# A change to a kernel

A Trainium2 kernel in Tile for eight cores. Each change is traced through the code before it is run; then its result is given, and at the end why.

## The inputs

From the reference program:

~~~python
kernel_name = 'mk_flamingo_gated_d1_seqx_r4_7b7fe6'
~~~

The reference program's inputs, by name, type and shape, before any split over the cores:

~~~text
x: bfloat16 [2, 1024, 256]
ctx_768: bfloat16 [2, 154, 192]
g_xattn: bfloat16 [1]
g_ffn: bfloat16 [1]
L0_xattn_Wq: bfloat16 [256, 1024]
L0_xattn_Wk: bfloat16 [192, 1024]
L0_xattn_Wv: bfloat16 [192, 1024]
L0_xattn_Wo: bfloat16 [1024, 256]
L0_xattn_bo: bfloat16 [256]
L0_ffn_ln_gamma: bfloat16 [256]
L0_ffn_ln_beta: bfloat16 [256]
L0_ffn_router_w: bfloat16 [8, 256]
L0_ffn_gate_up_w: bfloat16 [8, 1024, 256]
L0_ffn_down_w: bfloat16 [8, 256, 512]
~~~

## The kernel

This version passes the check below.

~~~python
import math
from concourse import bass, dve_ops, mybir
from concourse.replica_groups import get_cc_xor_peer_info
from concourse.masks import make_identity, make_upper_triangular
AF = mybir.ActivationFunctionType
ALU = mybir.AluOpType
AX = mybir.AxisListType
BF = mybir.dt.bfloat16
F32 = mybir.dt.float32
I32 = mybir.dt.int32
ET = mybir.EngineType
CAP = 128.0
GROUPS = [list(range(8))]
CORES = ("core_a", "core_b", "hbm")
def input_shard_spec():
    return {
        "x": ("core_a", ("core_b", "hbm"), None),
        "ctx_768": ("core_a", None, None),
        "L0_ffn_gate_up_w": (None, CORES, None),
        "L0_ffn_down_w": (None, CORES, None),
    }
def kernel(tc, ins, outs):
    nc = tc.nc
    out = outs[0]
    pe, act, dve, pool = nc.tensor, nc.scalar, nc.vector, nc.gpsimd
    with tc.sbuf_pool(name="sb", bufs=1) as sb, tc.sbuf_pool(name="wk", bufs=2) as wk, \
            tc.psum_pool(name="ps", bufs=1) as ps:
        def bank(dt=F32):
            return ps.tile([128, 512 if dt == F32 else 1024], dt, name="ps_a", tag="a", bufs=7)
        def half(dt=F32):
            return ps.tile([128, 256 if dt == F32 else 512], dt, name="ps_h", tag="a", bufs=7)
        x_sb = sb.tile([128, 2, 256], BF, name="x_sb")
        c_sb = sb.tile([77, 2, 192], BF, name="c_sb")
        wq = sb.tile([128, 2, 1024], BF, name="wq")
        wkk = sb.tile([96, 2, 1024], BF, name="wkk")
        wv = sb.tile([96, 2, 1024], BF, name="wv")
        wo = sb.tile([128, 8, 256], BF, name="wo")
        wg = sb.tile([128, 8, 256], BF, name="wg")
        wd = sb.tile([128, 2, 512], BF, name="wd")
        rw = sb.tile([8, 256], BF, name="rw")
        bob = sb.tile([128, 256], BF, name="bob")
        gab = sb.tile([128, 256], BF, name="gab")
        beb = sb.tile([128, 256], BF, name="beb")
        gg = sb.tile([128, 2], BF, name="gg")
        def row(name, n):
            return ins[name][:].rearrange("(o d) -> o d", o=1).to_broadcast([128, n])
        nc.sync.dma_start(out=x_sb[:], in_=ins["x"][0].rearrange("(t p) d -> p t d", p=128))
        nc.scalar.dma_start(out=c_sb[:], in_=ins["ctx_768"][0].rearrange("(c p) d -> p c d", p=77))
        nc.sync.dma_start(out=wkk[:], in_=ins["L0_xattn_Wk"][:, :].rearrange("(c p) d -> p c d", p=96))
        nc.scalar.dma_start(out=wq[:], in_=ins["L0_xattn_Wq"][:, :].rearrange("(c p) d -> p c d", p=128))
        nc.sync.dma_start(out=wg[:], in_=ins["L0_ffn_gate_up_w"][:, :, :].rearrange("e f d -> f e d"))
        nc.scalar.dma_start(out=wv[:], in_=ins["L0_xattn_Wv"][:, :].rearrange("(c p) d -> p c d", p=96))
        nc.sync.dma_start(out=wd[:], in_=ins["L0_ffn_down_w"][:, :, :].rearrange("(b e) d f -> (e d) b f", b=2))
        nc.sync.dma_start(out=wo[:], in_=ins["L0_xattn_Wo"][:, :].rearrange("(c p) d -> p c d", p=128))
        nc.sync.dma_start(out=gg[:, 0:1], in_=row("g_xattn", 1))
        nc.sync.dma_start(out=gg[:, 1:2], in_=row("g_ffn", 1))
        nc.sync.dma_start(out=bob[:], in_=row("L0_xattn_bo", 256))
        nc.sync.dma_start(out=rw[:], in_=ins["L0_ffn_router_w"][:, :])
        nc.sync.dma_start(out=gab[:], in_=row("L0_ffn_ln_gamma", 256))
        nc.sync.dma_start(out=beb[:], in_=row("L0_ffn_ln_beta", 256))
        weights = sb.tile([128, 4, 8, 2, 384], BF, name="weights")
        every = [weights[:, q] for q in range(4)]
        sent = [sb.tile([128, 2, 384], BF, name=f"sent{q}") for q in range(4)]
        mine = sb.tile([128, 2, 256], BF, name="mine")
        gat = [sb.tile([128, 2, 256], BF, name=f"gat{t}") for t in range(1, 8)]
        of = out[:, :, :].rearrange("b (r t p) d -> (b r) p t d", r=4, t=2, p=128)
        cm = tc.collective(replica_groups=GROUPS, sems=11,
                           shared_outs=[e[:] for e in every] + [g[:] for g in gat])
        with cm as cc, tc.manual_schedule(engines={ET.PE, ET.Activation, ET.DVE, ET.Pool}):
            warm = sb.tile([128, 512], BF, name="warm")
            dve.memset(warm[:], 0.0)
            wact = sb.tile([128, 1], F32, name="wact")
            act.activation(wact[:], warm[:, 0:1], AF.Exp)
            ident = sb.tile([128, 128], BF, name="ident")
            make_identity(nc, ident[:])
            mhalf = sb.tile([128, 2], F32, name="mhalf")
            dve.memset(mhalf[:], -0.5)
            ctxT = sb.tile([96, 2, 160], BF, name="ctxT")
            dve.memset(ctxT[:, :, 154:160], 0.0)
            kT = sb.tile([128, 8, 160], BF, name="kT")
            dve.memset(kT[:, :, 154:160], 0.0)
            vA = sb.tile([128, 16, 65], BF, name="vA")
            dve.memset(vA[:, :, 64:65], 1.0)
            vR = sb.tile([128, 4, 65], BF, name="vR")
            dve.memset(vR[:, :, 64:65], 0.0)
            for j in range(4):
                dve.memset(vR[32 * j:32 * j + 26, :, 64:65], 1.0)
            onec = sb.tile([128, 1], BF, name="onec")
            dve.memset(onec[:], 1.0)
            fourc = sb.tile([128, 1], BF, name="fourc")
            dve.memset(fourc[:], 4.0)
            top2 = sb.tile([128, 2, 8], F32, name="top2")
            dve.memset(top2[:], 3e38)
            def busy(n):
                wm = bank()
                for i in range(n):
                    pe.matmul(wm[:], warm[:, 0:128], warm[:], start=True, stop=True)
            busy(6)
            st = sb.tile([128, 2, 6], F32, name="st0")
            mv = sb.tile([128, 2, 2], F32, name="mv0")
            for t in range(2):
                dve.bn_stats(out=st[:, t, :], in_=x_sb[:, t, :])
            for t in range(2):
                dve.bn_aggr(out=mv[:, t, :], in_=st[:, t, :])
            ve = sb.tile([128, 2], F32, name="ve0")
            dve.tensor_scalar(out=ve[:], in0=mv[:, :, 1], scalar1=1e-5, scalar2=None, op0=ALU.add)
            rs = sb.tile([128, 2], F32, name="rs0")
            pool.tensor_tensor(out=rs[:], in0=ve[:], in1=mhalf[:], op=ALU.pow)
            tp = half(BF)
            for c in range(2):
                for k in range(2):
                    pe.transpose(tp[0:96, k * 256 + c * 78:k * 256 + c * 78 + 77],
                                 c_sb[:, c, k * 96:(k + 1) * 96], ident[0:77, 0:77])
            for c in range(2):
                dve.tensor_copy(
                    out=ctxT[:, :, c * 77:c * 77 + 77],
                    in_=tp[0:96, 0:512].rearrange("p (k n) -> p k n", k=2)[:, :, c * 78:c * 78 + 77])
            busy(1)
            upper = sb.tile([128, 128], BF, name="upper")
            make_upper_triangular(nc, upper[:], val=1.0, diag=True)
            iota_f = sb.tile([128, 128], BF, name="iota_f")
            iota_i = sb.tile([128, 128], I32, name="iota_i")
            pool.iota(iota_i[:], pattern=[[1, 128]], base=1, channel_multiplier=0)
            pool.tensor_copy(out=iota_f[:], in_=iota_i[:])
            iota_p = sb.tile([128, 1], F32, name="iota_p")
            iota_j = sb.tile([128, 1], I32, name="iota_j")
            pool.iota(iota_j[:], pattern=[[1, 1]], base=1, channel_multiplier=1)
            pool.tensor_copy(out=iota_p[:], in_=iota_j[:])
            NH = 3
            xe_sb, hd_sb = [], []
            for i in range(NH):
                xe_sb.append(sb.tile([128, 2, 128], BF, name=f"xe{i}"))
                hd_sb.append(sb.tile([128, 128, 4], BF, name=f"hd{i}"))
                pool.memset(hd_sb[i][:], 0.0)
            def project_k(g):
                p_ = bank()
                n = min(3, 8 - 3 * g)
                for i in range(n):
                    p = 3 * g + i
                    for k in range(2):
                        pe.matmul(p_[:, i * 154:(i + 1) * 154], wkk[:, k, p * 128:(p + 1) * 128],
                                  ctxT[:, k, 0:154], start=(k == 0), stop=(k == 1))
                act.activation(kT[:, 3 * g:3 * g + n, 0:154],
                               p_[:, 0:n * 154].rearrange("p (a n) -> p a n", a=n), AF.Copy)
            xnT = sb.tile([128, 2, 256], BF, name="xnT")
            xn = sb.tile([128, 2, 256], BF, name="xn")
            qT = sb.tile([128, 8, 256], BF, name="qT")
            def project_q(t, g, on_act):
                ts = slice(t * 128, (t + 1) * 128)
                p_ = bank()
                for i in range(4):
                    p = 4 * g + i
                    for k in range(2):
                        pe.matmul(p_[:, i * 128:(i + 1) * 128], wq[:, k, p * 128:(p + 1) * 128],
                                  xnT[:, k, ts], start=(k == 0), stop=(k == 1))
                dst, src = qT[:, 4 * g:4 * g + 4, ts], p_[:].rearrange("p (a n) -> p a n", a=4)
                if on_act:
                    act.activation(dst, src, AF.Copy, scale=0.125)
                else:
                    dve.tensor_scalar(out=dst, in0=src, scalar1=0.125, scalar2=None, op0=ALU.mult)
            def project_v(hf):
                p_ = bank()
                for k in range(2):
                    pe.matmul(p_[:], ctxT[:, k, 0:128], wv[:, k, hf * 512:(hf + 1) * 512],
                              start=(k == 0), stop=(k == 1))
                dve.tensor_copy(out=vA[:, hf * 8:hf * 8 + 8, 0:64], in_=p_[:].rearrange("p (h c) -> p h c", h=8))
            def project_rest():
                p_ = bank()
                for hf in range(2):
                    for j in range(4):
                        c0 = hf * 512 + j * 128
                        for k in range(2):
                            pe.matmul(p_[32 * j:32 * j + 32, hf * 128:hf * 128 + 128], ctxT[:, k, 128:160],
                                      wv[:, k, c0:c0 + 128], start=(k == 0), stop=(k == 1))
                dve.tensor_copy(out=vR[:, :, 0:64], in_=p_[:, 0:256].rearrange("p (a c) -> p a c", a=4))
            def flip_gate_up(q, on_act):
                tp = half(BF)
                for i in range(2):
                    for k in range(2):
                        pe.transpose(tp[:, (2 * i + k) * 128:(2 * i + k + 1) * 128],
                                     wg[:, 2 * q + i, k * 128:(k + 1) * 128], ident[:])
                dst, src = sent[q][:, :, 0:256], tp[:, 0:512].rearrange("p (e n) -> p e n", e=2)
                if on_act:
                    act.activation(dst, src, AF.Copy)
                else:
                    dve.tensor_copy(out=dst, in_=src)
            def flip_down(b, on_act):
                tp = half(BF)
                for j in range(4):
                    pe.transpose(tp[:, j * 128:(j + 1) * 128], wd[:, b, j * 128:(j + 1) * 128], ident[:])
                tv = tp[:, 0:512].rearrange("p (j e d) -> p e j d", j=4, e=4)
                for q in range(2):
                    dst = sent[2 * b + q][:, :, 256:384].rearrange("p e (j d) -> p e j d", j=4)
                    if on_act:
                        act.activation(dst, tv[:, 2 * q:2 * q + 2], AF.Copy)
                    else:
                        dve.tensor_copy(out=dst, in_=tv[:, 2 * q:2 * q + 2])
            def send_weights(q):
                n = cc.remote_dma_broadcast_einops(every[q][:], sent[q][:], remote_sem=cc.sems[q],
                                                   repeat="R p e f -> S p R e f")
                cc.wait_inc(cc.sems[q], n, acquire=[every[q][:]])
            PTs = [sb.tile([128, 2, 2, 4, 128], BF, name=f"PT{t}") for t in range(2)]
            PRs = [sb.tile([128, 2, 2, 128], BF, name=f"PR{t}") for t in range(2)]
            def scores_rest(t):
                ts = slice(t * 128, (t + 1) * 128)
                R = [bank() for _ in range(2)]
                for p in range(8):
                    j, g2 = p % 4, p // 4
                    for s in range(2):
                        pe.matmul(R[s][32 * j:32 * j + 32, g2 * 128:(g2 + 1) * 128],
                                  kT[64 * s:64 * s + 64, p, 128:160], qT[64 * s:64 * s + 64, p, ts],
                                  start=True, stop=True)
                for s in range(2):
                    act.activation(PRs[t][:, s].rearrange("p a n -> p (a n)"), R[s][:, 0:256], AF.Exp)
            def scores(t, g2):
                ts = slice(t * 128, (t + 1) * 128)
                S = [bank() for _ in range(2)]
                for i in range(4):
                    p = 4 * g2 + i
                    for s in range(2):
                        pe.matmul(S[s][:, i * 128:(i + 1) * 128], kT[64 * s:64 * s + 64, p, 0:128],
                                  qT[64 * s:64 * s + 64, p, ts], start=True, stop=True)
                for s in range(2):
                    act.activation(PTs[t][:, g2, s].rearrange("p a n -> p (a n)"), S[s][:], AF.Exp)
            tg = sb.tile([128, 2], F32, name="tg")
            rT = sb.tile([128, 2, 8], BF, name="rT")
            xb = sb.tile([128, 2, 256], F32, name="xb")
            lb = sb.tile([128, 8], F32, name="lb")
            beT = sb.tile([128, 256], BF, name="beT")
            def small_vectors():
                tp = half(BF)
                for k in range(2):
                    pe.transpose(tp[:, k * 16:k * 16 + 8], rw[:, k * 128:(k + 1) * 128], ident[0:8, 0:8])
                tpv = tp[:, 0:32].rearrange("p (k n) -> p k n", k=2)
                dve.tensor_copy(out=rT[:], in_=tpv[:, :, 0:8])
                tp = half(BF)
                for k in range(2):
                    pe.transpose(tp[:, k * 128:(k + 1) * 128], beb[:, k * 128:(k + 1) * 128], ident[:])
                act.activation(beT[:], tp[:, 0:256], AF.Copy)
            def router_bias():
                B = half()
                for k in range(2):
                    pe.matmul(B[:, 0:8], beT[:, k * 128:(k + 1) * 128], rT[:, k, :], start=(k == 0), stop=(k == 1))
                act.activation(lb[:], B[:, 0:8], AF.Copy)
            bt = sb.tile([128, 256], F32, name="bt")
            def add_bias():
                pool.tensor_scalar(out=bt[:], in0=bob[:], scalar1=tg[:, 0:1], scalar2=None, op0=ALU.mult)
                for t in range(2):
                    pool.tensor_tensor(out=xb[:, t, :], in0=bt[:], in1=x_sb[:, t, :], op=ALU.add)
            x1s = [sb.tile([128, 256], F32, name=f"x1_{t}") for t in range(2)]
            ons = [sb.tile([128, 16, 64], BF, name=f"on{t}") for t in range(2)]
            oTs = [sb.tile([128, 8, 128], BF, name=f"oT{t}") for t in range(2)]
            rcs = sb.tile([128, 2, 16], F32, name="rcs")
            def attend(t):
                on, oT, rc = ons[t], oTs[t], rcs[:, t]
                onf = on[:].rearrange("p h c -> p (h c)")
                on5 = on[:].rearrange("p (g j s) c -> p g j s c", g=2, j=4)
                for j in range(4):
                    O = bank()
                    for i in range(4):
                        g, s = divmod(i, 2)
                        pe.matmul(O[:, i * 65:i * 65 + 65], PTs[t][:, g, s, j, :], vA[:, 8 * g + 2 * j + s, :],
                                  start=(i == 0), stop=False, skip_group_check=True)
                    for i in range(4):
                        g, s = divmod(i, 2)
                        pe.matmul(O[:, i * 65:i * 65 + 65], PRs[t][32 * j:32 * j + 32, s, g, :],
                                  vR[32 * j:32 * j + 32, i, :], start=False, stop=(i == 3), skip_group_check=True)
                    yield
                    Ov = O[:, 0:260].rearrange("p (g s c) -> p g s c", g=2, s=2)
                    dve.reciprocal(out=rc[:, 4 * j:4 * j + 4].rearrange("p (g s) -> p g s", g=2), in_=Ov[:, :, :, 64])
                    if t == 1 and j % 2 == 0:
                        for i in range(4):
                            act.activation(on5[:, i // 2, j, i % 2], O[:, i * 65:i * 65 + 64], AF.Copy,
                                           scale=rc[:, 4 * j + i:4 * j + i + 1])
                        yield
                        continue
                    dve.tensor_tensor(out=on5[:, :, j], in0=Ov[:, :, :, 0:64],
                                      in1=rc[:, 4 * j:4 * j + 4].rearrange("p (g s) -> p g s", g=2)[:, :, :, None]
                                      .to_broadcast([128, 2, 2, 64]), op=ALU.mult)
                    yield
                for hf in range(2):
                    tp = half(BF)
                    for c in range(4):
                        c4 = 4 * hf + c
                        pe.transpose(tp[:, c * 128:(c + 1) * 128], onf[:, c4 * 128:(c4 + 1) * 128], ident[:])
                    if t == 1 and hf == 1:
                        act.activation(oT[:, 4 * hf:4 * hf + 4].rearrange("p a n -> p (a n)"), tp[:, 0:512], AF.Copy)
                    else:
                        dve.tensor_copy(out=oT[:, 4 * hf:4 * hf + 4].rearrange("p a n -> p (a n)"), in_=tp[:, 0:512])
                    yield
            xf = sb.tile([128, 2, 256], BF, name="xf")
            xg = sb.tile([128, 2, 256], BF, name="xg")
            xgT = sb.tile([128, 2, 256], BF, name="xgT")
            xz = sb.tile([128, 2, 256], F32, name="xz")
            ss = sb.tile([128, 2], F32, name="ss")
            sq = sb.tile([128, 256], BF, name="sq")
            ve1 = sb.tile([128, 2, 2], F32, name="ve1")
            rr = sb.tile([128, 2, 2], F32, name="rr")
            su = sb.tile([128, 2], F32, name="su")
            lc = sb.tile([128, 2, 8], F32, name="lc")
            top = sb.tile([128, 2, 8], F32, name="top")
            nm = sb.tile([128, 2], F32, name="nm")
            ex = sb.tile([128, 2, 8], F32, name="ex")
            sm = sb.tile([128, 2], F32, name="sm")
            rest = sb.tile([128, 2, 8], F32, name="rest")
            mask = sb.tile([128, 2, 8], BF, name="mask")
            pos = sb.tile([128, 2, 8], F32, name="pos")
            posb = sb.tile([128, 2, 8], BF, name="posb")
            pr = sb.tile([128, 2, 8], F32, name="pr")
            cnt = sb.tile([1, 16], I32, name="cnt")
            cn2 = sb.tile([1, 16], I32, name="cn2")
            fl2 = sb.tile([1, 1], I32, name="fl2")
            over = sb.tile([1, 1], I32, name="over")
            ST = sb.tile([128, 2, 8, 128], BF, name="ST")
            flat = "p t e -> p (t e)"
            def now(eng, ins_of):
                return ins_of()
            Ws = {}
            def project_out(t, do):
                for c in range(8):
                    do(pe, lambda: pe.matmul(Ws[t][:, 0:256], oTs[t][:, c, :], wo[:, c, :], start=(c == 0), stop=(c == 7)))
            tps, Ls = {}, {}
            def residual(t):
                dve.scalar_tensor_tensor(out=x1s[t][:], in0=Ws[t][:, 0:256], scalar=tg[:, 0:1], in1=xb[:, t, :],
                                         op0=ALU.mult, op1=ALU.add, accum_out=su[:, t:t + 1])
            def mean(t):
                dve.tensor_scalar(out=su[:, t:t + 1], in0=su[:, t:t + 1], scalar1=-1.0 / 256, scalar2=None, op0=ALU.mult)
            def centre(t):
                dve.scalar_tensor_tensor(out=xg[:, t], in0=x1s[t][:], scalar=su[:, t:t + 1], in1=gab[:],
                                         op0=ALU.add, op1=ALU.mult)
                act.activation(sq[:], x1s[t][:], AF.Square, bias=su[:, t:t + 1], accum_out=ss[:, t:t + 1])
            def flip_x(t):
                tps[t] = half(BF)
                for k in range(2):
                    pe.transpose(tps[t][:, k * 128:(k + 1) * 128], xg[:, t, k * 128:(k + 1) * 128], ident[:])
            def flipped_x(t):
                dve.tensor_copy(out=xgT[:, t], in_=tps[t][:, 0:256])
            def rescale(t):
                dve.tensor_scalar(out=ve1[:, t, 1:2], in0=ss[:, t:t + 1], scalar1=(1.0 + 1e-5) / 256, scalar2=1e-10,
                                  op0=ALU.mult, op1=ALU.add)
                dve.tensor_scalar(out=ve1[:, t, 0:1], in0=ss[:, t:t + 1], scalar1=1.0 / 256, scalar2=1e-5,
                                  op0=ALU.mult, op1=ALU.add)
                pool.tensor_tensor(out=rr[:, t, 1:2], in0=ve1[:, t, 1:2], in1=mhalf[:, 0:1], op=ALU.pow)
            def rescale_skip():
                pool.tensor_tensor(out=rr[:, :, 0], in0=ve1[:, :, 0], in1=mhalf[:], op=ALU.pow)
            def route(t):
                Ls[t] = L = half()
                for k in range(2):
                    pe.matmul(L[:, 0:8], xgT[:, t, k * 128:(k + 1) * 128], rT[:, k, :], start=(k == 0), stop=(k == 1))
            flag = sb.tile([1, 1], I32, name="flag")
            def check_range():
                cl = wk.tile([128, 32], F32, name="cl")
                gd = wk.tile([128, 32], BF, name="gd")
                rcf = rcs[:].rearrange("p t h -> p (t h)")
                dve.tensor_scalar(out=cl[:], in0=rcf, scalar1=1e-30, scalar2=1e20, op0=ALU.max, op1=ALU.min)
                dve.tensor_tensor(out=gd[:], in0=cl[:], in1=rcf, op=ALU.is_equal)
                yield
                F = half()
                pe.matmul(F[0:1, 0:32], onec[:], gd[:], start=True, stop=True)
                yield
                dve.tensor_reduce(out=flag[:], in_=F[0:1, 0:32], axis=AX.X, op=ALU.min)
                yield
            vR2 = sb.tile([32, 2, 4, 2, 65], BF, name="vR2")
            sP = sb.tile([128, 2, 160], BF, name="sP")
            sT = sb.tile([128, 2, 128], BF, name="sT")
            sR = sb.tile([32, 2, 128], BF, name="sR")
            qp = sb.tile([128, 128], BF, name="qp")
            kp = sb.tile([128, 154], BF, name="kp")
            vp = sb.tile([128, 2, 65], BF, name="vp")
            vrp = sb.tile([32, 2, 65], BF, name="vrp")
            sm3 = sb.tile([128, 6], F32, name="sm3")
            def attend_less_max(t):
                ts = slice(t * 128, (t + 1) * 128)
                for j in range(4):
                    dve.tensor_copy(out=vR2[:, :, j], in_=vR[32 * j:32 * j + 32].rearrange("p (g s) c -> p g s c", g=2))
                vRf = vR2[:].rearrange("p g j s c -> p (g j s) c")
                with tc.For_i(0, 8) as p:
                    S = [bank(), bank()]
                    O = half()
                    tp = half(BF)
                    dve.tensor_copy(out=qp[:], in_=qT[:, bass.ds(p, 1), ts].rearrange("p a n -> p (a n)"))
                    dve.tensor_copy(out=kp[:], in_=kT[:, bass.ds(p, 1), 0:154].rearrange("p a n -> p (a n)"))
                    dve.tensor_copy(out=vp[:], in_=vA[:, bass.ds(p * 2, 2), :])
                    dve.tensor_copy(out=vrp[:], in_=vRf[:, bass.ds(p * 2, 2), :])
                    for s in range(2):
                        pe.matmul(S[s][:, 0:154], qp[64 * s:64 * s + 64, :], kp[64 * s:64 * s + 64, :],
                                  start=True, stop=True)
                    for s in range(2):
                        dve.tensor_reduce(out=sm3[:, s:s + 1], axis=AX.X, op=ALU.max, in_=S[s][:, 0:154])
                    dve.tensor_scalar(out=sm3[:, 2:4], in0=sm3[:, 0:2], scalar1=-1.0, scalar2=None, op0=ALU.mult)
                    for s in range(2):
                        act.activation(sP[:, s, 0:154], S[s][:, 0:154], AF.Exp, bias=sm3[:, 2 + s:3 + s])
                        pe.transpose(tp[:, s * 256:s * 256 + 128], sP[:, s, 0:128], ident[:])
                        pe.transpose(tp[0:26, s * 256 + 128:s * 256 + 256], sP[:, s, 128:154], ident[:])
                        dve.tensor_copy(out=sT[:, s], in_=tp[:, s * 256:s * 256 + 128])
                        dve.tensor_copy(out=sR[0:26, s], in_=tp[0:26, s * 256 + 128:s * 256 + 256])
                        o = O[:, 65 * s:65 * s + 65]
                        pe.matmul(o, sT[:, s], vp[:, s, :], start=True, stop=False)
                        pe.matmul(o, sR[0:26, s], vrp[0:26, s, :], start=False, stop=True)
                    ov = O[:, 0:130].rearrange("p (s c) -> p s c", s=2)
                    dve.reciprocal(out=sm3[:, 4:6], in_=ov[:, :, 64])
                    dve.tensor_tensor(out=ons[t][:, bass.ds(p * 2, 2), :], in0=ov[:, :, 0:64],
                                      in1=sm3[:, 4:6][:, :, None].to_broadcast([128, 2, 64]), op=ALU.mult)
                onf = ons[t][:].rearrange("p h c -> p (h c)")
                tp = bank(BF)
                for c in range(8):
                    pe.transpose(tp[:, c * 128:c * 128 + 128], onf[:, c * 128:c * 128 + 128], ident[:])
                dve.tensor_copy(out=oTs[t][:].rearrange("p a n -> p (a n)"), in_=tp[:])
                Ws[t] = half()
                project_out(t, now)
            def choose():
                for t in range(2):
                    dve.scalar_tensor_tensor(out=lc[:, t], in0=Ls[t][:, 0:8], scalar=rr[:, t, 1:2], in1=lb[:],
                                             op0=ALU.mult, op1=ALU.add)
                lcf = lc[:].rearrange(flat)
                dve.tensor_scalar(out=lcf, in0=lcf, scalar1=10000.0, scalar2=-10000.0, op0=ALU.min, op1=ALU.max)
                for t in range(2):
                    dve.max(out=top[:, t], in_=lc[:, t])
                dve.tensor_scalar(out=nm[:], in0=top[:, :, 0], scalar1=-1.0, scalar2=None, op0=ALU.mult)
                dve.tensor_copy(out=top2[:, :, 0:2], in_=top[:, :, 0:2])
                for t in range(2):
                    dve.match_replace(out=rest[:, t], in_to_replace=top2[:, t], in_values=lc[:, t], imm_value=-1e30)
                    act.activation(ex[:, t], lc[:, t], AF.Exp, bias=nm[:, t:t + 1], accum_out=sm[:, t:t + 1])
                dve.tensor_scalar(out=mask[:].rearrange(flat), in0=rest[:].rearrange(flat), scalar1=-1e20, scalar2=None,
                                  op0=ALU.is_lt)
                Ls["C"] = C = half()
                for i in range(2):
                    for t in range(2):
                        pe.matmul(C[0:1, 8 * i:8 * i + 8], (onec, fourc)[i][:], mask[:, t], start=(t == 0), stop=(t == 1))
                pe.matmul(C[:, 16:24], upper[:], mask[:, 0], start=True, stop=True)
                pe.matmul(C[:, 24:32], upper[:], mask[:, 1], start=True, stop=False)
                pe.matmul(C[:, 24:32], onec[:].to_broadcast([128, 128]), mask[:, 0], start=False, stop=True)
                def count(i):
                    dve.tensor_scalar(out=cnt[:, 8 * i:8 * i + 8], in0=C[0:1, 8 * i:8 * i + 8], scalar1=(1.0, 4.0)[i],
                                      scalar2=(1.0, 4.0)[i] * CAP, op0=ALU.max, op1=ALU.min)
                dve.tensor_scalar(out=sm[:], in0=sm[:], scalar1=1e-8, scalar2=None, op0=ALU.add)
                dve.reciprocal(out=sm[:], in_=sm[:])
                count(0)
                dve.tensor_tensor(out=pr[:], in0=ex[:], in1=sm[:][:, :, None].to_broadcast([128, 2, 8]), op=ALU.mult)
                dve.tensor_tensor(out=pos[:].rearrange(flat), in0=C[:, 16:32], in1=mask[:].rearrange(flat), op=ALU.mult)
                dve.tensor_scalar(out=pr[:].rearrange(flat), in0=pr[:].rearrange(flat), scalar1=1e-8, scalar2=1.0,
                                  op0=ALU.max, op1=ALU.min)
                count(1)
            def to_lists():
                dve.tensor_copy(out=posb[:].rearrange(flat), in_=pos[:].rearrange(flat))
            def spill():
                dve.tensor_scalar(out=cn2[:, 0:8], in0=Ls["C"][0:1, 0:8], scalar1=-CAP, scalar2=1.0,
                                  op0=ALU.add, op1=ALU.max)
            def inverse(h):
                G = bank(BF)
                for t in range(2):
                    for e in range(4):
                        pe.transpose(G[:, (4 * t + e) * 128:(4 * t + e + 1) * 128],
                                     posb[:, t, 4 * h + e:4 * h + e + 1].to_broadcast([128, 128]), ident[:])
                yield
                for t in range(2):
                    dve.tensor_scalar(out=ST[:, t, h * 4:h * 4 + 4, :].rearrange("p e n -> p (e n)"),
                                      in0=G[:, t * 512:t * 512 + 512], scalar1=iota_p[:], scalar2=None,
                                      op0=ALU.is_equal)
                    yield
            def full_norm(t):
                xs = wk.tile([128, 256], F32, name="xs")
                act.activation(xs[:], xg[:, t], AF.Copy, scale=rr[:, t, 1:2])
                pool.tensor_tensor(out=xf[:, t], in0=xs[:], in1=beb[:], op=ALU.add)
            def skip_path(t):
                rz = wk.tile([128, 1], F32, name="rz")
                dve.tensor_scalar(out=rz[:], in0=rr[:, t, 0:1], scalar1=tg[:, 1:2], scalar2=None, op0=ALU.mult)
                tz = wk.tile([128, 256], F32, name="tz")
                dve.tensor_scalar(out=tz[:], in0=x1s[t][:], scalar1=su[:, t:t + 1], scalar2=rz[:],
                                  op0=ALU.add, op1=ALU.mult)
                pool.tensor_tensor(out=xz[:, t], in0=tz[:], in1=x1s[t][:], op=ALU.add)
            regs = {}
            kr = {(en, v): eng.to_reg(v) for en, eng, vs in
                  ((ET.PE, pe, (1, 4)), (ET.Activation, act, (1, 2, 4, 128)), (ET.DVE, dve, (1,))) for v in vs}
            def extents(src, *of):
                for en, eng, c0, dims in (
                        (ET.PE, pe, 0, (((1, 0),), ((4, 0),))),
                        (ET.Activation, act, 0, (((1, 0), (128, 2)), ((1, 4), (4, 0)))),
                        (ET.DVE, dve, 8, (((1, 0),),))):
                    if en not in of:
                        continue
                    def shape(n):
                        return [(kr[en, st], kr[en, num] if num else n) for st, num in dim] + \
                            [(kr[en, 1], kr[en, 1])] * (4 - len(dim))
                    _, n = nc.values_load_multi_w_load_instructions(
                        src[0:1, c0:c0 + 8], [en], min_val=1, max_val=512,
                        skip_runtime_bounds_check_because="a count clamped to 1 ... 128 slots")
                    for k, dim in enumerate(dims):
                        srs = [eng.shape_register(8 * k + e) for e in range(8)]
                        for q in range(2):
                            eng.move_shape(srs[4 * q:4 * q + 4], [shape(n[e]) for e in range(4 * q, 4 * q + 4)])
                        regs[en, k] = srs
            Ps, ys = {}, {}
            late = [False]
            ids = {}
            posx = sb.tile([128, 3, 2], F32, name="posx")
            prx = sb.tile([128, 3, 2], F32, name="prx")
            poxb = sb.tile([128, 3, 2], BF, name="poxb")
            cf = sb.tile([1, 8], F32, name="cf")
            cm = sb.tile([1, 8], F32, name="cm_")
            ci = sb.tile([1, 8], mybir.dt.uint32, name="ci")
            eid = sb.tile([1, 12], I32, name="eid")
            def weight(e, r, cs):
                if not late[0]:
                    return every[e // 2][:, r, e % 2, cs]
                return weights[:, bass.ds(ids["q"][e], 1), r, bass.ds(ids["o"][e], 1), cs]
            def flat2(w):
                return w.rearrange("p a b n -> p (a b n)") if late[0] else w
            def flat3(w):
                return w.rearrange("p a r b n -> p (a r) (b n)") if late[0] else w
            def spread(e, t):
                return ST[:, 0, 2 * e + t, :] if late[0] else ST[:, t, e, :]
            def place(e, *ts):
                if e not in Ps:
                    Ps[e] = wk.tile([128, 2, 128], BF, name="P", bufs=8)
                for t in ts or (0, 1):
                    (pool if not late[0] and 3 <= e < 6 else dve).tensor_scalar(out=Ps[e][:, t], in0=iota_f[:], scalar1=posx[:, e, t:t + 1] if late[0] else pos[:, t, e:e + 1],
                                      scalar2=prx[:, e, t:t + 1] if late[0] else pr[:, t, e:e + 1], op0=ALU.is_equal, op1=ALU.mult)
            def dispatch(e):
                rp, ra = regs[ET.PE, 0][e], regs[ET.Activation, 0][e]
                X = half()
                Xv = X[:].rearrange("p (k n) -> p k n", k=2)
                for k in range(2):
                    for t in range(2):
                        pe.matmul(Xv[:, k, :].shape_from_register(rp), xf[:, t, k * 128:(k + 1) * 128],
                                  Ps[e][:, t].shape_from_register(rp), start=(t == 0), stop=(t == 1),
                                  skip_group_check=True)
                act.activation(xe_sb[e % NH][:].shape_from_register(ra), Xv.shape_from_register(ra), AF.Copy)
            def gate_up(e):
                rp, rp4 = regs[ET.PE, 0][e], regs[ET.PE, 1][e]
                ra, rd = regs[ET.Activation, 1][e], regs[ET.DVE, 0][e]
                xe, hd = xe_sb[e % NH], hd_sb[e % NH]
                GU = [bank() for _ in range(2)]
                GUv = [g[:].rearrange("p (n j) -> p n j", j=4) for g in GU]
                sl = wk.tile([128, 128, 4], BF, name="sl", bufs=3)
                for g in range(2):
                    for j in range(4):
                        for k in range(2):
                            pe.matmul(GUv[g][:, :, j].shape_from_register(rp4),
                                      flat2(weight(e, 4 * g + j, slice(k * 128, (k + 1) * 128))),
                                      xe[:, k, :].shape_from_register(rp), start=(k == 0), stop=(k == 1),
                                      skip_group_check=True)
                    if g == 0:
                        act.activation(sl[:].shape_from_register(ra), GUv[0].shape_from_register(ra), AF.Silu)
                dve.custom_op(dve_ops.TENSOR_MUL_SAT, out=hd[:].rearrange("p n j -> p (n j)").shape_from_register(rd),
                              in0=GU[1][:].shape_from_register(rd),
                              in1=sl[:].rearrange("p n j -> p (n j)").shape_from_register(rd), s0=3.3e38, s1=-3.3e38)
            def down(e):
                y = half()
                for j in range(4):
                    pe.matmul(y[:], hd_sb[e % NH][:, :, j], flat3(weight(e, slice(0, 8), slice(256 + j * 32, 288 + j * 32))),
                              start=(j == 0), stop=(j == 3))
                ys[e] = wk.tile([128, 256], BF, name="ys", bufs=3)
                act.activation(ys[e][:], y[:], AF.Copy)
            def combine(e, first=True):
                if "Y" not in ys:
                    ys["Y"] = ps.tile([128, 512], F32, name="ps_y", tag="y", bufs=1)
                Y = ys["Y"]
                for t in range(2):
                    pe.matmul(Y[:, t * 256:t * 256 + 256], spread(e, t), ys[e][:], start=(first and e == 0 and t == 0),
                              stop=(e == 7), skip_group_check=True)
            def again():
                dve.tensor_copy(out=cf[:], in_=cn2[:, 0:8])
                dve.max(out=cm[:], in_=cf[:])
                dve.max_index(out=ci[:], in_max=cm[:], in_values=cf[:])
                dve.tensor_copy(out=cn2[:, 0:8], in_=cm[:])
                dve.tensor_scalar(out=cn2[:, 8:16], in0=cm[:], scalar1=4.0, scalar2=None, op0=ALU.mult)
                cii = ci[:, 0:3].bitcast(I32)
                dve.tensor_scalar(out=eid[:, 0:3], in0=cii, scalar1=1, scalar2=None, op0=ALU.logical_shift_right)
                dve.tensor_scalar(out=eid[:, 3:6], in0=cii, scalar1=1, scalar2=None, op0=ALU.bitwise_and)
                dve.tensor_copy(out=eid[:, 6:9], in_=cii)
                for eng, key, c0, top_ in ((ET.DVE, "e", 6, 7), (ET.PE, "q", 0, 3), (ET.PE, "o", 3, 1)):
                    _, ids[key] = nc.values_load_multi_w_load_instructions(
                        eid[0:1, c0:c0 + 3], [eng], min_val=0, max_val=top_,
                        skip_runtime_bounds_check_because="parts of expert numbers below 8")
                extents(cn2, ET.Activation, ET.PE, ET.DVE)
                for e in range(3):
                    es = bass.ds(ids["e"][e], 1)
                    dve.tensor_scalar(out=posx[:, e, :], in0=pos[:, :, es].rearrange("p t n -> p (t n)"), scalar1=-CAP,
                                      scalar2=None, op0=ALU.add)
                    dve.tensor_copy(out=prx[:, e, :], in_=pr[:, :, es].rearrange("p t n -> p (t n)"))
                dve.tensor_copy(out=poxb[:], in_=posx[:])
                Ps.clear()
                late[0] = True
                for e in range(3):
                    place(e)
                    dispatch(e)
                G = bank(BF)
                for e in range(3):
                    for t in range(2):
                        c = (2 * e + t) * 128
                        pe.transpose(G[:, c:c + 128], poxb[:, e, t:t + 1].to_broadcast([128, 128]), ident[:])
                gate_up(0)
                dve.tensor_scalar(out=ST[:, 0, 0:6, :].rearrange("p e n -> p (e n)"), in0=G[:, 0:768],
                                  scalar1=iota_p[:], scalar2=None, op0=ALU.is_equal)
                for e in range(3):
                    if e < 2:
                        gate_up(e + 1)
                    down(e)
                    combine(e, False)
                late[0] = False
                result(0)
                result(1)
            def redo():
                for t in range(2):
                    attend_less_max(t)
                    residual(t)
                    mean(t)
                    centre(t)
                    flip_x(t)
                    flipped_x(t)
                    rescale(t)
                    route(t)
                for h in hd_sb:
                    dve.memset(h[:], 0.0)
                full_norm(0)
                full_norm(1)
                rescale_skip()
                choose()
                to_lists()
                spill()
                extents(cnt, ET.Activation, ET.PE, ET.DVE)
                for t in range(2):
                    for _ in inverse(t):
                        pass
                    skip_path(t)
                Ps.clear()
                experts()
                again()
            def experts():
                for e in range(3):
                    place(e)
                    dispatch(e)
                for e in range(2):
                    gate_up(e)
                for e in range(8):
                    if e + 3 < 8:
                        place(e + 3)
                    if e + 2 < 8:
                        gate_up(e + 2)
                    if e + 3 < 8:
                        dispatch(e + 3)
                    down(e)
                    combine(e)
            def result(t):
                dve.scalar_tensor_tensor(out=mine[:, t], in0=ys["Y"][:, t * 256:t * 256 + 256], scalar=tg[:, 1:2],
                                         in1=xz[:, t], op0=ALU.mult, op1=ALU.add)
            def gather():
                for arm in tc.SwitchCoreId([ET.Pool]):
                    rank = arm.logical % 8
                    for d in range(1, 8):
                        p = get_cc_xor_peer_info(arm.logical, d, node_id_4=arm.node_id_4)
                        if d == rank:
                            cc.remote_dma(gat[d - 1][:].rearrange("p t d -> p (t d)"),
                                          mine[:].rearrange("p t d -> p (t d)"), remote_sem=cc.sems[3 + d],
                                          pid=p.peer_pid, routing_id=p.peer_routing_id,
                                          dma_engine_mask=p.peer_dma_mask)
                        elif not rank:
                            cc.wait_inc(cc.sems[3 + d], bin(p.peer_dma_mask).count("1"), acquire=[gat[d - 1][:]])
                for r in (0, 4, 1, 5, 2, 6, 3, 7):
                    (nc.sync, nc.scalar)[r // 4].dma_start(out=of[r], in_=gat[r - 1][:] if r else mine[:])
            for t in range(2):
                dve.tensor_scalar(out=xn[:, t, :], in0=x_sb[:, t, :], scalar1=mv[:, t, 0:1], scalar2=rs[:, t:t + 1],
                                  op0=ALU.subtract, op1=ALU.mult)
            project_k(0)
            project_k(1)
            tp = half(BF)
            for t in range(2):
                for k in range(2):
                    pe.transpose(tp[:, (2 * k + t) * 128:(2 * k + t + 1) * 128], xn[:, t, k * 128:(k + 1) * 128], ident[:])
            dve.tensor_copy(out=xnT[:].rearrange("p k n -> p (k n)"), in_=tp[:])
            project_k(2)
            busy(2)
            project_q(0, 0, True)
            project_q(0, 1, True)
            flip_gate_up(0, False)
            flip_gate_up(1, False)
            busy(1)
            scores_rest(0)
            scores(0, 0)
            project_v(0)
            flip_down(0, False)
            send_weights(0)
            send_weights(1)
            project_v(1)
            scores(0, 1)
            project_rest()
            project_q(1, 0, True)
            act.activation(tg[:], gg[:], AF.Tanh)
            project_q(1, 1, False)
            a0, a1 = attend(0), attend(1)
            kc = check_range()
            def go(g, n=1):
                for _ in range(n):
                    next(g, None)
            go(a0, 3)
            add_bias()
            for t in range(7):
                pool.memset(gat[t][:], 0.0)
            scores_rest(1)
            scores(1, 0)
            go(a0, 4)
            scores(1, 1)
            go(a0)
            go(a0, 2)
            flip_gate_up(2, False)
            flip_down(1, False)
            send_weights(2)
            go(a1)
            go(a1, 2)
            go(a1, 2)
            go(a1, 2)
            small_vectors()
            Ws[0] = half()
            project_out(0, now)
            go(a1)
            go(a1)
            residual(0)
            mean(0)
            go(a1)
            centre(0)
            Ws[1] = half()
            project_out(1, now)
            flip_x(0)
            residual(1)
            flipped_x(0)
            mean(1)
            centre(1)
            rescale(0)
            flip_x(1)
            route(0)
            flipped_x(1)
            rescale(1)
            router_bias()
            full_norm(0)
            route(1)
            flip_gate_up(3, True)
            full_norm(1)
            send_weights(3)
            rescale_skip()
            busy(6)
            choose()
            busy(3)
            act.activation(wact[:], warm[:, 0:1], AF.Silu)
            extents(cnt, ET.Activation, ET.PE)
            i0, i1 = inverse(0), inverse(1)
            place(0)
            dispatch(0)
            to_lists()
            go(i0)
            place(1)
            dispatch(1)
            place(2)
            extents(cnt, ET.DVE)
            gate_up(0)
            spill()
            place(3)
            go(i0)
            go(i0)
            dispatch(2)
            gate_up(1)
            for e in range(8):
                if 1 <= e < 3:
                    place(e + 3)
                    place(e + 5)
                if e + 2 < 8:
                    gate_up(e + 2)
                if e + 3 < 8:
                    dispatch(e + 3)
                down(e)
                if e:
                    combine(e - 1)
                if e == 0:
                    go(i1)
                    go(kc)
                if e == 1:
                    go(i1, 2)
                if e == 2:
                    go(kc)
                if e == 3:
                    go(kc)
                    dve.tensor_reduce(out=over[:], in_=cn2[:, 0:8], axis=AX.X, op=ALU.max)
                    dve.tensor_scalar(out=fl2[:], in0=flag[:], scalar1=-1.0, scalar2=129.0, op0=ALU.mult, op1=ALU.add)
                    dve.tensor_tensor(out=over[:], in0=over[:], in1=fl2[:], op=ALU.max)
                    skip_path(0)
                    skip_path(1)
                if e == 5:
                    most = nc.values_load(over[0:1, 0:1], min_val=0, max_val=1024,
                                          skip_runtime_bounds_check_because="a count of at most 256 tokens")
            combine(7)
            result(0)
            result(1)
            with tc.If(most > 1):
                again()
                good = nc.values_load(flag[0:1, 0:1], min_val=0, max_val=128,
                                      skip_runtime_bounds_check_because="a count of at most 128 tokens")
                with tc.If(good < 128):
                    redo()
            gather()
~~~

## The check

Each version is built for the chip and then run in the instruction-level simulator with its race detector on. The run must end, and the outputs must be finite and agree with the reference within bounds. A version can fail by a data race, a semaphore race, a deadlock, NaN or inf, wrong values, a read of memory that it has not written, or a refusal by the build. The simulator fills memory that was never written with NaN and refuses most reads of bytes that still belong to an earlier tile. Tile gives a tile its slot at its first write; tiles of one tag take their slots in the order in which the code first writes them, while other ready work may be reordered; a deadlock over slots is found when the kernel is built.

## Change 1, to the kernel above

~~~diff
--- before.py
+++ after.py
@@ -71,6 +71,8 @@
             dve.memset(warm[:], 0.0)
             wact = sb.tile([128, 1], F32, name="wact")
             act.activation(wact[:], warm[:, 0:1], AF.Exp)
+            shift = sb.tile([128, 1], F32, name="shift")
+            dve.memset(shift[:], -40.0)
             ident = sb.tile([128, 128], BF, name="ident")
             make_identity(nc, ident[:])
             mhalf = sb.tile([128, 2], F32, name="mhalf")
@@ -211,7 +213,8 @@
                                   kT[64 * s:64 * s + 64, p, 128:160], qT[64 * s:64 * s + 64, p, ts],
                                   start=True, stop=True)
                 for s in range(2):
-                    act.activation(PRs[t][:, s].rearrange("p a n -> p (a n)"), R[s][:, 0:256], AF.Exp)
+                    act.activation(PRs[t][:, s].rearrange("p a n -> p (a n)"), R[s][:, 0:256], AF.Exp,
+                                   bias=shift[:])
             def scores(t, g2):
                 ts = slice(t * 128, (t + 1) * 128)
                 S = [bank() for _ in range(2)]
@@ -221,7 +224,8 @@
                         pe.matmul(S[s][:, i * 128:(i + 1) * 128], kT[64 * s:64 * s + 64, p, 0:128],
                                   qT[64 * s:64 * s + 64, p, ts], start=True, stop=True)
                 for s in range(2):
-                    act.activation(PTs[t][:, g2, s].rearrange("p a n -> p (a n)"), S[s][:], AF.Exp)
+                    act.activation(PTs[t][:, g2, s].rearrange("p a n -> p (a n)"), S[s][:], AF.Exp,
+                                   bias=shift[:])
             tg = sb.tile([128, 2], F32, name="tg")
             rT = sb.tile([128, 2, 8], BF, name="rT")
             xb = sb.tile([128, 2, 256], F32, name="xb")
@@ -352,7 +356,7 @@
                 cl = wk.tile([128, 32], F32, name="cl")
                 gd = wk.tile([128, 32], BF, name="gd")
                 rcf = rcs[:].rearrange("p t h -> p (t h)")
-                dve.tensor_scalar(out=cl[:], in0=rcf, scalar1=1e-30, scalar2=1e20, op0=ALU.max, op1=ALU.min)
+                dve.tensor_scalar(out=cl[:], in0=rcf, scalar1=1e-30, scalar2=1e30, op0=ALU.max, op1=ALU.min)
                 dve.tensor_tensor(out=gd[:], in0=cl[:], in1=rcf, op=ALU.is_equal)
                 yield
                 F = half()
~~~

### Trace

1. The hunks, in order.
 - Hunk 1: a new `shift` tile in pool `sb`, [128, 1] F32, tag `shift`, filled by `dve.memset(shift[:], -40.0)`.
 - Hunk 2: `scores_rest` gives its Exp `bias=shift[:]`. It reads banks R[0], R[1] (columns 0:256) and writes PRs[t][:, s].
 - Hunk 3: `scores` does the same, from S[0], S[1] (512 columns) into PTs[t][:, g2, s].
 - Hunk 4: the upper clamp in `check_range` goes from 1e20 to 1e30. No semaphore, PSUM tag or shape changes.

2. Is `shift` written before its first read? The only writer is the memset over all 128 partitions, placed after the first `act.activation(wact[:], ...)` and before `make_identity`. The first reader is `scores_rest(0)`, traced after `flip_gate_up(1, False)`. This is a DVE-to-ACT dependency on a Tile tile, so Tile makes the wait. No later line writes `shift`, and its bufs=1 slot has a tag of its own, so no other tile takes it. The name is not reused in the kernel, and the closures are defined after the assignment. Closed by the single memset.

3. Is the operand legal? ACTIVATE computes `func(scale * in + bias)` with a [128,1] per-partition bias allowed, as the Trainium skill's ScalarE page states. The output has 128 partitions, as does `shift`; `centre` already uses the same form with F32 `su`. The input is fp32 PSUM and the bias is in SBUF. The added memset has no inputs, so the two-quadrant VectorE hazard does not concern it. Space grows by one small padded slot. Legal.

4. Do all terms of one softmax get the same shift? PTs is written for t=0,1, g2=0,1, s=0,1 by `scores`, with bias -40. PRs is written for t=0,1, s=0,1 by `scores_rest`, with bias -40. The denominator comes from the same operands: `vA[:, :, 64:65]` is 1.0 and `vR[32 * j:32 * j + 26, :, 64:65]` is 1.0. So numerator and denominator both carry e^-40, and `on5` receives `Ov * rc`, where it cancels. For j=0, j=2 at t=1, the ACT path scales by `rc` from the same bank, with equal effect.

5. What of the padding keys? Columns 154:160 of kT are zero, so rows 26 to 31 of each 32-row group score 0, and PRs there becomes e^-40, about 4.2e-18, where it was 1. The matching vR rows have values from ctxT columns 154:160, memset to 0, and a ones column left at 0.0. Their contribution stays zero, so the mix is undisturbed.

6. Does the smaller scale lose precision or underflow? PT and PR are bf16, whose exponent range is that of fp32. A score of 0 gives 4.2e-18. With 154 such keys the sum is 6.5e-16 and rc is 1.5e15. A product of 4.2e-18 with a value near 1 is far above 1e-38; PSUM accumulates in fp32. Terms below about 1e-38 need a score below about -47. Next to an accepted sum of at least 1e-30 these are at most about 1e-8 each. Relative rounding in bf16 is as before. `rcs` is F32, so 1.5e15 fits.

7. Does the guard still work? With ordinary scores rc near 1.5e15 lies between 1e-30 and 1e30, so `is_equal` yields 1 and the column count over 128 partitions is 128. Then `fl2` is 129-128 = 1 and the guard itself asks for nothing. The old 1e20 would also have accepted 1.5e15, but the new bound moves the lower score limit to about -29 rather than about -6. By the code's arithmetic alone, an all-zero sum gives inf, which the clamp would turn to 1e30, unequal, so the guard would ask for `redo`. At the high end rc below 1e-30 means a sum above 1e30, with scores near 109; the fp32 overflow lies near 128, and infinity gives rc 0, unequal to 1e-30. Both ends are caught before the result is wrong.

8. Is `redo` consistent? `attend_less_max` uses `bias=sm3[:, 2 + s:3 + s]`, its own maximum, on its own scores, and overwrites `ons` and `oTs`. It reads neither PTs nor PRs nor `shift`; no mixture of scales arises. The range bounds of `values_load` are untouched, since the flag is still a count from 0 to 128.

9. Bank and slot order: the Exp instructions still read the same R and S banks in the same sequence, and the added wait on an early memset points backwards in program order. No cycle can close through it.

10. Forecast: no fault found. The riskiest new access is the Exp read of `shift` in `scores_rest(0)`, closed by `dve.memset(shift[:], -40.0)`; the numerical risk is closed by `dve.reciprocal` over the equally shifted column 64. The version should pass.

Verdict before the run: it passes the check (chance of passing: 94 in 100).

### Result

The version passed the check.

## Why change 1 passed

A near version produced NaN or inf:

~~~text
concourse.bass_interp.WorkerFailure: Worker process crashed during simulation: 1 (exit code 1), 2 (exit code 1), 3 (exit code 1), 4 (exit code 1), 5 (exit code 1), 6 (exit code 1), 7 (exit code 1), 8 (exit code 1)
Worker 1 raised bass_rust.NonfiniteError: dt.float32@ps_a_367_set:[[512, 128], [1, 256]]_acted has 12475 nonfinite elements, 38.0706787109375%
(The other workers' errors are in this exception's `raised`, and on stderr.)
~~~

From that version to this one:

~~~diff
--- before.py
+++ after.py
@@ -72,4 +72,6 @@
             wact = sb.tile([128, 1], F32, name="wact")
             act.activation(wact[:], warm[:, 0:1], AF.Exp)
+            shift = sb.tile([128, 1], F32, name="shift")
+            dve.memset(shift[:], -40.0)
             ident = sb.tile([128, 128], BF, name="ident")
             make_identity(nc, ident[:])
@@ -212,5 +214,6 @@
                                   start=True, stop=True)
                 for s in range(2):
-                    act.activation(PRs[t][:, s].rearrange("p a n -> p (a n)"), R[s][:, 0:256], AF.Exp, scale=1000.0)
+                    act.activation(PRs[t][:, s].rearrange("p a n -> p (a n)"), R[s][:, 0:256], AF.Exp,
+                                   bias=shift[:])
             def scores(t, g2):
                 ts = slice(t * 128, (t + 1) * 128)
@@ -222,5 +225,6 @@
                                   qT[64 * s:64 * s + 64, p, ts], start=True, stop=True)
                 for s in range(2):
-                    act.activation(PTs[t][:, g2, s].rearrange("p a n -> p (a n)"), S[s][:], AF.Exp, scale=1000.0)
+                    act.activation(PTs[t][:, g2, s].rearrange("p a n -> p (a n)"), S[s][:], AF.Exp,
+                                   bias=shift[:])
             tg = sb.tile([128, 2], F32, name="tg")
             rT = sb.tile([128, 2, 8], BF, name="rT")
@@ -353,5 +357,5 @@
                 gd = wk.tile([128, 32], BF, name="gd")
                 rcf = rcs[:].rearrange("p t h -> p (t h)")
-                dve.tensor_scalar(out=cl[:], in0=rcf, scalar1=1e-30, scalar2=1e20, op0=ALU.max, op1=ALU.min)
+                dve.tensor_scalar(out=cl[:], in0=rcf, scalar1=1e-30, scalar2=1e30, op0=ALU.max, op1=ALU.min)
                 dve.tensor_tensor(out=gd[:], in0=cl[:], in1=rcf, op=ALU.is_equal)
                 yield
~~~

The place most likely to break is the Exp in `scores_rest` and `scores`: its results feed both the numerators and, through `vA[:, :, 64:65]` and `vR[32 * j:32 * j + 26, :, 64:65]`, the denominator. Every one of these Exp calls has the same `bias=shift[:]`, so each term carries e^-40, and the reciprocal of column 64 in `attend` cancels it. `dve.memset(shift[:], -40.0)` writes all 128 partitions once, and Tile orders it before the reads. The sum for near-zero scores is about 154 × 4.2e-18 = 6.5e-16, so `rcs` is about 1.5e15, within either upper clamp.

The near version had `scale=1000.0` in those two calls. Its message names an activation result from a [128, 256] fp32 `ps_a` operand, 12475 of 32768 elements nonfinite. Among the activations, only the Exp calls in `scores_rest` read 256 contiguous columns of an fp32 `ps_a` bank, as `R[s][:, 0:256]`, so the stop is there. ScalarE computes `func(scale * in + bias)`, as the skill page states, so any score above about 0.089 becomes an argument above 88.7 and exceeds fp32. With unit scale and bias -40 the score would have to exceed about 128.7. The checker stops at the nonfinite activation, before `check_range` could send the work to `redo`.

On a chip. No chip run of this version is shown, and a pass in the simulator leaves that open.

The trace in hindsight. The forecast was right. Step 4 decided it: the same shift on every PTs and PRs write, and the ones columns in the denominator. Step 6 gave the sizes, and 4.2e-18, 6.5e-16 and 1.5e15 recompute. Step 7 is false in "Both ends are caught before the result is wrong": the near version's message shows a nonfinite activation stopping the run at the Exp itself, so an overflow there never reaches the guard in this check. The pass settles that these inputs raise no overflow. No run of the redo path on inputs that overflow is shown.

To carry over. When a constant is put into the Exp of a softmax, check that numerator and denominator get the same one, that `scale * in + bias` stays below fp32 overflow at the activation itself, and that any guard on the reciprocal still brackets the new sums.
